# Two cross-attention layers, an MLP, then grouped-query cross-attention with layer norm

A Trainium2 kernel in raw Bass, and a series of changes to it. Each change is traced through the code, then its result is given.

The kernel runs two 16-head cross-attention layers and an MLP over eight batches, then a last cross-attention in which eight key/value heads each serve four query heads, and a closing layer norm. In that last part each batch's heads pass through a pipeline: the tensor engine computes scores and transposes probabilities, the vector engine adds the mask and takes row maxima, and the scalar engine applies the exponentials and copies out of PSUM. While one batch finishes, the next batch's input turn, keys, queries, values and four query pairs are slotted between the scores, sharing `b_ps` and `c_ps`. Scores alternate between `s_ps[0]` and `s_ps[1]`, and score number n waits on `rmax1` until the score two before it has been read. Hand-overs between engines use counting semaphores, most of them pre-raised by `CREDIT` so that early counts may be negative.

## The inputs

The reference program's inputs, by name, type and shape:

~~~text
x: float32 [8, 112, 512]
ctx_2048: float32 [8, 375, 512]
mask_Bx1xSxS2_ff0: float32 [8, 1, 112, 375]
L0_xattn_ln1_scale: float32 [512]
L0_xattn_ln1_offset: float32 [512]
L0_xattn_wq1: float32 [512, 2048]
L0_xattn_bq1: float32 [2048]
L0_xattn_wk1: float32 [512, 2048]
L0_xattn_bk1: float32 [2048]
L0_xattn_wv1: float32 [512, 2048]
L0_xattn_bv1: float32 [2048]
L0_xattn_wo1: float32 [2048, 512]
L0_xattn_bo1: float32 [512]
L0_xattn_bias_k1: float32 [1, 1, 16, 128]
L0_xattn_bias_v1: float32 [1, 1, 16, 128]
L0_xattn_ln2_scale: float32 [512]
L0_xattn_ln2_offset: float32 [512]
L0_xattn_wq2: float32 [512, 2048]
L0_xattn_bq2: float32 [2048]
L0_xattn_wk2: float32 [512, 2048]
L0_xattn_bk2: float32 [2048]
L0_xattn_wv2: float32 [512, 2048]
L0_xattn_bv2: float32 [2048]
L0_xattn_wo2: float32 [2048, 512]
L0_xattn_bo2: float32 [512]
L0_xattn_bias_k2: float32 [1, 1, 16, 128]
L0_xattn_bias_v2: float32 [1, 1, 16, 128]
L0_xattn_ln_mlp_scale: float32 [512]
L0_xattn_ln_mlp_offset: float32 [512]
L0_xattn_w_fc1: float32 [512, 2048]
L0_xattn_b_fc1: float32 [2048]
L0_xattn_w_fc2: float32 [2048, 512]
L0_xattn_b_fc2: float32 [512]
L1_xattn_Wq: float32 [512, 512]
L1_xattn_bq: float32 [512]
L1_xattn_Wk: float32 [512, 128]
L1_xattn_bk: float32 [128]
L1_xattn_Wv: float32 [512, 128]
L1_xattn_bv: float32 [128]
L1_xattn_Wo: float32 [512, 512]
L1_xattn_bo: float32 [512]
L1_xattn_gamma: float32 [512]
L1_xattn_beta: float32 [512]
~~~

## The kernel

This version passes the check below. Parts that the changes do not touch are left out, as marked.

~~~python
from contextlib import ExitStack
import numpy as np
import concourse.bass as bass
from concourse import mybir
from concourse.alu_op_type import AluOpType as ALU
F32 = mybir.dt.float32
F32R = mybir.dt.float32r
ACT = mybir.ActivationFunctionType
AX = mybir.AxisListType
P = 128
B, S, D = 8, 112, 512
T = 375
T1 = T + 1
C = D // P
LAYERS = 2
H, HD = 16, 128
G = 4
HG = H // G
TILES = [(0, 128), (128, 128), (256, T1 - 256)]
NT = len(TILES)
F = 2048
MG = F // D
FT = D // P
KV, HS = 8, 16
J = 4
PAIRS = KV // 2
ORDER = [2 * p + a for a in range(2) for p in range(PAIRS)]
PICK = 2 * HS + PAIRS * P
HB = B // 2
SETS = LAYERS * G
BODIES = SETS * B
MLP_BLOCK = SETS * 4
LAST_BLOCK = MLP_BLOCK + 2 * MG
# ... lines 34 to 36 left out
CREDIT = 8
FIRST = 0
LN_STEPS = 2 * B + 6
PASSES = ((0, 0), (0, 1), (1, 0))
P_BK, P_BIASK, P_LAYER = 0, H, 2 * H
P_NORM = LAYERS * P_LAYER
P_FC1 = P_NORM + 3 * 2 * C
P_BK1 = P_FC1 + F // P
P_ALL = P_BK1 + 1
def build(nc, x_d, ctx_d, mask_d, w_d, wkv_d, par_d, pick_d, rows_d, wrow_d, gb_d, out_d, stop_after=None):
    st = ExitStack()
    with st:
        def sb(name, shape, dt=F32):
            return st.enter_context(nc.sbuf_tensor(name, shape, dt))
        def sem(name):
            return st.enter_context(nc.semaphore(name))
        def f32(ap):
            return ap.bitcast(F32)
        bank = [st.enter_context(nc.psum_tensor(f"bank{i}", [P, 512], F32)) for i in range(8)]
# ... lines 56 to 101 left out
        VW = NT * KV * 2 * HS
        v_wide = v_all[:, 0:2 * VW].rearrange("p (s i k n) -> p s i k n", s=2, i=NT, k=KV)
        PT = NT * J * S
# ... lines 105 to 110 left out
        SLOT_FREE = (-1, 0, 0, 0, 0, 1, 1, 1)
        xb_sb = hT_flat[0:S, 2 * PT:2 * PT + D]
        k_rows = [raw[:, 2 * C * P + 2 * PT:2 * C * P + 2 * PT + T], hT_flat[:, 2 * PT + D:2 * PT + D + T]]
        pick_raw = hT_flat[:, 0:PICK]
        c_ps, t1_ps = bank[1], (t_ps, a_ps, bank[0])
        on_sb = sb("on_sb", [P, J * S])
        zsum1 = sb("zsum1", [S, 2, J, KV])
# ... lines 118 to 144 left out
        def credit(eng, sems):
            for s in sems.values():
                eng.sem_inc(s, CREDIT)
        def settle(eng):
            eng.sem_inc(waited, 1)
        def w_of(kind, lo):
            return w_split[:, kind, lo, :].rearrange("p (c n) -> p c n", c=4)
        WV, WQ, WK, WO = range(4)
        W1, W2 = 0, 1
        LQ, LO = 0, 1
# ... lines 155 to 157 left out
            def context(n, b, slot):
                sp.wait_ge(ctx_lo, n - 1 + CREDIT)
                sp.dma_start(ctx_raw[:, slot], ctx_d[b]).then_inc(ctx_loaded[slot], 16)
# ... lines 161 to 206 left out
            def keys_of(i):
                sp.wait_ge(k1_lo, i + 1 + CREDIT)
                for k in range(KV):
                    kv = ORDER[k]
                    sp.wait_ge(kh_out, KV * i + k - 1 + CREDIT)
                    for part in range(4):
                        first = kv % 2 * 4 * HS + part * HS
                        sp.dma_start(k_rows[k % 2][first:first + HS, :], f32(kh_s[kv * HS:(kv + 1) * HS, part % 2, 1:T1])
                                     ).then_inc(rows_loaded[k % 2], 16)
# ... lines 216 to 243 left out
            def add_bias_rows(times):
                pool.wait_ge(bo_loaded, (times + 1) * 16)
                for b in range(B):
                    pool.wait_ge(hn_out, times * B + b + 1 + CREDIT)
                    pool.tensor_tensor(x_sb[:, b, :], x_sb[:, b, :], bo_bc[:, :], ALU.add).then_inc(bo_add, 1)
            def body(n, bb, g):
                pool.wait_ge(v_out, NT * n + 1 + CREDIT)
                settle(pool)
                pool.tensor_copy(v_sb[0:1, bb, 0, :], wrow[0:1, 2, :]).then_inc(v_row, 1)
                for h in range(HG):
                    pool.wait_ge(s_mm, HG * n + h - 1 + CREDIT)
                    settle(pool)
                    pool.tensor_copy(kT_s[:, h % 2, :, 0:1], f32(kbias_s[:, :, bass.ds(g * HG + h, 1)])).then_inc(k_col, 1)
# ... lines 257 to 276 left out
            def take_x(b):
                pool.wait_ge(ht_mm, (LAYERS + 1) * B + b + CREDIT)
                settle(pool)
                pool.tensor_copy(xb_sb.unsqueeze(1), x_sb[:, bass.ds(b, 1), :]).then_inc(x_taken, 1)
                pool.tensor_tensor(x_sb[:, bass.ds(b, 1), :], x_sb[:, bass.ds(b, 1), :], bo_bc[:, :].unsqueeze(1),
                                   ALU.add).then_inc(bo_add, 1)
# ... lines 283 to 285 left out
            def context_lo(i, slot):
                pool.wait_ge(ctx_hi, BODIES + i + 1 + CREDIT)
                settle(pool)
                pool.tensor_tensor(ctx_s[:, slot, 1, :, 1:T1], ctx_raw[:, slot], f32(ctx_s[:, slot, 0, :, 1:T1]),
                                   ALU.subtract).then_inc(ctx_lo, 1)
# ... lines 291 to 316 left out
        def _(act):
            credit(act, by_act)
            act.wait_ge(par_loaded, 16)
            def split_block(kind, slot, loads, chunks=range(4)):
                act.wait_ge(w_loaded[slot], loads * 16)
                for c in chunks:
                    cols = slice(c * D, (c + 1) * D)
                    act.activation(w_split[:, kind, 0, cols], w_raw[:, slot, cols], ACT.Copy).then_inc(w_hi, 1)
            def split_context(n, slot, loads):
                act.wait_ge(ctx_loaded[slot], 16 * loads)
                act.wait_ge(k_mm, HG * (n - 1) + CREDIT)
                act.activation(ctx_s[:, slot, 0, :, 1:T1], ctx_raw[:, slot], ACT.Copy).then_inc(ctx_hi, 1)
            def split_h(n, b):
                act.wait_ge(q_mm, n + CREDIT)
                settle(act)
                act.activation(hb_s[:, 0], hT[:, :, b, :], ACT.Copy).then_inc(hb_hi, 1)
            def key_hi(n, h, lay, g):
                act.wait_ge(k_mm, HG * n + h + 1 + CREDIT)
                act.wait_ge(s_mm, HG * n + h - 1 + CREDIT)
                settle(act)
                act.activation(kT_s[:, h % 2, 0, 1:T1], k_ps[h % 2][:, 1:T1], ACT.Identity,
                               bias=par[:, bass.ds(lay * P_LAYER + P_BK + g * HG + h, 1)]).then_inc(k_hi, 1)
            def exps(n, h):
                act.wait_ge(max_done, HG * n + h + 1 + CREDIT)
                act.wait_ge(t_mm, HG * n + h - 1 + CREDIT)
                act.activation(p_sb[:, h % 2, 0:T1], s_ps[h % 2][0:S, 0:T1], ACT.Exp, bias=nmax[:, 0, h:h + 1],
                               accum_out=zsum[:, 0, h:h + 1]).then_inc(exp_done, 1)
            def probs_out(n, h):
                act.wait_ge(t_mm, HG * n + h + 1 + CREDIT)
                act.wait_ge(pv_mm, HG * n + h - 1 + CREDIT)
                act.activation(pT_sb[:, h % 2, :], t_ps[:, 0:NT * S], ACT.Copy).then_inc(pt_out, 1)
            def heads_hi(n):
                act.wait_ge(pv_mm, HG * (n + 1) + CREDIT)
                act.wait_ge(y_mm, n + CREDIT)
                act.activation(oT_s[:, 0], o_ps[:, 0:HG * S].rearrange("p (h q) -> p h q", h=HG),
                               ACT.Copy).then_inc(o_hi, 1)
            def queries_hi(n, bk, scale):
                act.wait_ge(qt_mm, n + 1 + CREDIT)
                act.activation(qT_s[:, 0], bk[:, 0:HG * S].rearrange("p (h q) -> p h q", h=HG), ACT.Copy,
                               scale=scale).then_inc(qt_hi, 1)
# ... lines 357 to 378 left out
            def norm(times):
                act.wait_ge(ln_step, LN_STEPS * times + 2 * B + 1 + CREDIT)
                act.activation(rstd[:, 1, :], rstd[:, 0, :], ACT.Sqrt).then_inc(root, 1)
# ... lines 382 to 447 left out
            def split_context1(i, slot, loads):
                act.wait_ge(ctx_loaded[slot], 16 * loads)
                act.wait_ge(kc_mm, i - 1 + CREDIT)
                act.activation(ctx_s[:, slot, 0, :, 1:T1], ctx_raw[:, slot], ACT.Copy).then_inc(ctx_hi, 1)
            def input_hi(i):
                act.wait_ge(ht_mm, (LAYERS + 1) * B + i + 1 + CREDIT)
                act.wait_ge(q_mm, BODIES + i + CREDIT)
                act.activation(hb_s[:, 0], b_ps[:, 0:C * S].rearrange("p (c q) -> p c q", c=C), ACT.Copy).then_inc(hb_hi, 1)
            def keys1_hi(i):
                act.wait_ge(kc_mm, i + 1 + CREDIT)
                act.wait_ge(kh_out, KV * i + CREDIT)
                act.activation(kh_s[:, 0, 1:T1], c_ps[:, 1:T1], ACT.Identity, bias=par[:, P_BK1:P_BK1 + 1]).then_inc(k1_hi, 1)
            def picked_out(i, c):
                act.wait_ge(pick_mm, PAIRS * i + c + 1 + CREDIT)
                if i is not FIRST:
                    act.wait_ge(s1_mm, J * (KV * (i - 1) + PAIRS + c + 1) + CREDIT)
                act.activation(qh_all[:, c], (b_ps, c_ps)[c % 2][:, 0:J * S].rearrange("p (j q) -> p j q", j=J), ACT.Copy).then_inc(qh_out, 1)
            def exps1(i, slot, k, js):
                act.wait_ge(nmax1, KV * i + k + 1 + CREDIT)
                for j in js:
                    p = p_sb[:, k % 2 * J + j, 0:T]
                    act.activation(p, p, ACT.Exp, bias=nmax[:, k % 2, j:j + 1],
                                   accum_out=zsum1[:, slot, j, ORDER[k]:ORDER[k] + 1]).then_inc(exp1, 1)
            def probs1_out(i, slot, k, t):
                if t == 0:
                    act.wait_ge(pv1_mm, 2 * i + SLOT_FREE[k] + CREDIT)
                act.wait_ge(t1_mm, NT * (KV * i + k) + t + 1 + CREDIT)
                act.activation(pT1[slot][k][:, t, :], t1_ps[t][:, 0:J * S], ACT.Copy).then_inc(pt1_out, 1)
            def sums_wide(i, slot, last):
                act.wait_ge(z1_inv, i + 1 + CREDIT)
                act.wait_ge(qt_mm, BODIES + i + (1 if last else 2) + CREDIT)
                act.activation(rz_wide, zsum1[:, slot].unsqueeze(3).broadcast_to([S, J, KV, HS]), ACT.Copy).then_inc(z_wide, 1)
            def sums_out(i):
                act.wait_ge(z_mm, i + 1 + CREDIT)
                act.wait_ge(o_lo, BODIES + i + CREDIT)
                act.activation(on_sb[:, :], b_ps[:, 0:J * S], ACT.Copy).then_inc(z_out, 1)
            def heads1_hi(i):
                act.wait_ge(o_norm, i + 1 + CREDIT)
                act.wait_ge(y_mm, BODIES + i + CREDIT)
                act.activation(oT_s[:, 0], on_sb[:, :].rearrange("p (j q) -> p j q", j=J), ACT.Copy).then_inc(o_hi, 1)
            def step(i, slot, k, late=None, soon=None, following=True):
                e = (i, slot, k + 1) if k + 1 < KV else (i + 1, 1 - slot, 0)
                probs1_out(i, slot, k, 0)
                if following:
                    exps1(*e, range(0, 1))
                if late:
                    late()
                probs1_out(i, slot, k, 2)
                if following:
                    exps1(*e, range(1, 4))
                if soon:
                    soon()
            def body1(i, slot, loads, last):
                if last:
                    for k in range(2, KV):
                        step(i, slot, k, following=k + 1 < KV)
                    sums_wide(i, slot, last)
                    sums_out(i)
                    heads1_hi(i)
                    return
                step(i, slot, 2, late=lambda: input_hi(i + 1))
                step(i, slot, 3, late=lambda: keys1_hi(i + 1))
                if loads is not None:
                    split_context1(i + 2, slot, loads)
                step(i, slot, 4, late=lambda: queries_hi(BODIES + i + 1, b_ps, SCALE1))
                step(i, slot, 5, soon=lambda: picked_out(i + 1, 0))
                step(i, slot, 6, soon=lambda: picked_out(i + 1, 1))
                step(i, slot, 7, late=lambda: sums_wide(i, slot, last), soon=lambda: picked_out(i + 1, 2))
                picked_out(i + 1, 3)
                step(i + 1, 1 - slot, 0, late=lambda: sums_out(i))
                heads1_hi(i)
                step(i + 1, 1 - slot, 1)
            input_hi(0)
            split_context1(1, 1, BODIES // 2 + 1)
            keys1_hi(0)
            queries_hi(BODIES, b_ps, SCALE1)
            for c in range(PAIRS):
                picked_out(FIRST, c)
            exps1(0, 0, 0, range(J))
            step(0, 0, 0)
            step(0, 0, 1)
            with act.Fori(0, B // 2 - 1) as t:
                for bb in range(2):
                    body1(2 * t + bb, bb, BODIES // 2 + t + 2, False)
            for bb in range(2):
                body1(B - 2 + bb, bb, None, bb == 1)
            norm(LAYERS + 1)
        @block.tensor
        def _(pe):
            credit(pe, by_pe)
            pe.wait_ge(consts, 5)
            def product(out, pairs, part=None):
                for i in part or range(len(pairs)):
                    l, r = pairs[i]
                    for k, (a, b) in enumerate(PASSES):
                        mm = pe.matmul(out, l(a), r(b), start=(i == 0 and k == 0),
                                       stop=(i == len(pairs) - 1 and k == len(PASSES) - 1))
                return mm
            def values(n, i, slot, w, part=None):
                first, rows = TILES[i]
                if i == 0:
                    pe.wait_ge(ctx_lo, n + 1 + CREDIT)
                    pe.wait_ge(w_lo, 16 * w + 4 + CREDIT)
                out = (a_ps, b_ps, a_ps)[i]
                if i == 2 and (part is None or 0 in part):
                    pe.wait_ge(v_out, NT * n + 1 + CREDIT)
                mm = product(out[0:rows, :], [
                    (lambda l, c=c: ctx_s[:, slot, l, c, first:first + rows], lambda l, c=c: w_of(WV, l)[:, c, :])
                    for c in range(C)], part)
                if part is None or C - 1 in part:
                    mm.then_inc(v_mm, 1)
            def queries(n, kind):
                pe.wait_ge(hb_lo, n + 1 + CREDIT)
                product(a_ps[0:S, :], [(lambda l, c=c: hb_s[:, l, c, :], lambda l, c=c: w_of(kind, l)[:, c, :])
                                       for c in range(C)]).then_inc(q_mm, 1)
            def queries_turn(n, out):
                pe.wait_ge(q_out, n + 1 + CREDIT)
                for h in range(HG):
                    mm = pe.transpose(out[:, h * S:(h + 1) * S], q_sb[:, h * P:(h + 1) * P], ident[0:S, 0:S])
                mm.then_inc(qt_mm, 1)
            def keys(n, h, slot):
                pe.wait_ge(k_lo, HG * n + h - 1 + CREDIT)
                product(k_ps[h % 2][:, 0:T1], [
                    (lambda l, c=c: w_of(WK, l)[:, c, h * P:(h + 1) * P], lambda l, c=c: ctx_s[:, slot, l, c, :])
                    for c in range(C)]).then_inc(k_mm, 1)
            def scores(n, h):
                pe.wait_ge(qt_lo, n + 1 + CREDIT)
                pe.wait_ge(k_lo, HG * n + h + 1 + CREDIT)
                pe.wait_ge(k_col, HG * n + h + 1 + CREDIT)
                pe.wait_ge(exp_done, HG * n + h - 1 + CREDIT)
                product(s_ps[h % 2][0:S, 0:T1], [(lambda l: qT_s[:, l, h, :], lambda l: kT_s[:, h % 2, l, :])]).then_inc(s_mm, 1)
            def probs_turn(n, h):
                pe.wait_ge(p_norm, HG * n + h + 1 + CREDIT)
                pe.wait_ge(pt_out, HG * n + h + CREDIT)
                for t in range(NT):
                    mm = pe.transpose(t_ps[:, t * S:(t + 1) * S], p_sb[:, h % 2, t * P:(t + 1) * P], ident[0:S, 0:S])
                mm.then_inc(t_mm, 1)
# ... lines 585 to 594 left out
            def project(n, kind, bk=b_ps):
                pe.wait_ge(o_lo, n + 1 + CREDIT)
                product(bk[0:S, :], [(lambda l, h=h: oT_s[:, l, h, :], lambda l, h=h: w_of(kind, l)[:, h, :])
                                       for h in range(HG)]).then_inc(y_mm, 1)
            def body(n, bb, w, last):
# ... lines 600 to 663 left out
            with pe.Fori(0, MG) as m:
                pe.wait_ge(w_lo, 4 * (MLP_BLOCK + 2 * m + 1) + CREDIT)
                for half in range(2):
                    for f in range(FT):
# ... lines 668 to 672 left out
                        product(bank[k % 4][:, 0:HB * S], [
                            (lambda l, c=c: w_of(W1, l)[:, c, f * P:(f + 1) * P], lambda l, c=c: hm_s[:, l, c, cols])
                            for c in range(C)]).then_inc(fc1_mm, 1)
                pe.wait_ge(w_lo, 4 * (MLP_BLOCK + 2 * m + 2) + CREDIT)
                for b in range(B):
                    pe.wait_ge(g_lo, 2 * FT * m + (FT if b < HB else 2 * FT) + CREDIT)
                    pe.wait_ge(m_add, B * m + b - 1 + CREDIT)
                    product(bank[4 + b % 2][0:S, :], [
                        (lambda l, f=f: g_s[:, l, f, b * S:(b + 1) * S], lambda l, f=f: w_of(W2, l)[:, f, :])
                        for f in range(FT)]).then_inc(fc2_mm, 1)
            pe.wait_ge(ht_even, B * C // 2 * (LAYERS + 1) + CREDIT)
            pe.wait_ge(ht_odd, B * C // 2 * (LAYERS + 1) + CREDIT)
            def input_turn(i):
                pe.wait_ge(x_taken, i + 1 + CREDIT)
                pe.wait_ge(z_out, i - 1 + CREDIT)
                for c in range(C):
                    mm = pe.transpose(b_ps[:, c * S:(c + 1) * S], xb_sb[:, c * P:(c + 1) * P], ident[0:S, 0:S])
                mm.then_inc(ht_mm, 1)
            def keys1(i, slot):
                pe.wait_ge(y_add, BODIES + i - 1 + CREDIT)
                pe.wait_ge(ctx_lo, BODIES + i + 1 + CREDIT)
                product(c_ps[:, 0:T1], [(lambda l, c=c: wk1_s[:, l, c, :], lambda l, c=c: ctx_s[:, slot, l, c, :])
                                        for c in range(C)]).then_inc(kc_mm, 1)
            def queries1(i):
                pe.wait_ge(hb_lo, BODIES + i + 1 + CREDIT)
                product(b_ps[0:S, :], [(lambda l, c=c: hb_s[:, l, c, :], lambda l, c=c: w_of(LQ, l)[:, c, :])
                                       for c in range(C)]).then_inc(q_mm, 1)
            def values1(i, slot, loads):
                pe.wait_ge(k1_lo, i + 1 + CREDIT)
                pe.wait_ge(ctx_loaded[slot], 16 * loads)
                for t in range(NT):
                    rows = P if t < NT - 1 else T - (NT - 1) * P
                    for c in range(C):
                        mm = pe.matmul(c_ps[0:rows, t * P:(t + 1) * P], ctx_raw[:, slot, c, t * P:t * P + rows],
                                       wkv_raw[:, 1, c, :], start=(c == 0), stop=(c == C - 1))
                mm.then_inc(vc_mm, 1)
            def pick_pair(i, c):
                if c == 0:
                    pe.wait_ge(qt_lo, BODIES + i + 1 + CREDIT)
                if c == 1:
                    pe.wait_ge(vc_out, i + 1 + CREDIT)
                if c >= 2:
                    pe.wait_ge(qh_out, PAIRS * i + c - 1 + CREDIT)
                for l in range(2):
                    first = c * P + 2 * HS * (1 - l)
                    mm = pe.matmul((b_ps, c_ps)[c % 2][:, 0:J * S], pick[:, first:first + P],
                                   qT_s[:, l, :, :].rearrange("p j q -> p (j q)"), start=(l == 0), stop=(l == 1))
                mm.then_inc(pick_mm, 1)
            def scores1(i, k, js):
                kv = ORDER[k]
                pe.wait_ge(qh_out, PAIRS * i + kv // 2 + 1 + CREDIT)
                pe.wait_ge(kh_out, KV * i + k + 1 + CREDIT)
                for j in js:
                    pe.wait_ge(rmax1, J * (KV * i + k) + j - 1 + CREDIT)
                    pe.matmul(s_ps[j % 2][0:S, 0:T1], qh_all[:, kv // 2, j, :], kh_all[:, kv, :],
                              start=True, stop=True).then_inc(s1_mm, 1)
            def probs1_turn(i, k):
                pe.wait_ge(exp1, J * (KV * i + k + 1) + CREDIT)
                for t in range(NT):
                    if t == 1:
                        pe.wait_ge(pt1_odd, KV * i + k + CREDIT)
                    else:
                        pe.wait_ge(pt1_out, 2 * (KV * i + k) + t // 2 - 1 + CREDIT)
                    for j in range(J):
                        mm = pe.transpose(t1_ps[t][:, j * S:(j + 1) * S],
                                          p_sb[:, k % 2 * J + j, t * P:(t + 1) * P], ident[0:S, 0:S])
                    mm.then_inc(t1_mm, 1)
            def heads1_out(i, slot, half):
                if half == 0:
                    pe.wait_ge(vc_out, i + 1 + CREDIT)
                    pe.wait_ge(o_norm, i + CREDIT)
                pe.wait_ge(pt1_out, 2 * (KV * i + PAIRS * (half + 1)) + CREDIT)
                pe.wait_ge(pt1_odd, KV * i + PAIRS * (half + 1) + CREDIT)
                for t in range(NT):
                    rows = P if t < NT - 1 else T - (NT - 1) * P
                    for c in range(PAIRS):
                        k = PAIRS * half + c
                        mm = pe.matmul(o_ps[2 * HS * c:2 * HS * (c + 1), 0:J * S], v_wide[0:rows, slot, t, ORDER[k], :],
                                       pT1[slot][k][0:rows, t, :], start=(half == 0 and t == 0), stop=(half == 1 and t == NT - 1))
                mm.then_inc(pv1_mm, 1)
            def sums_turn(i):
                pe.wait_ge(z_wide, i + 1 + CREDIT)
                for j in range(J):
                    mm = pe.transpose(b_ps[:, j * S:(j + 1) * S], q_sb[:, j * P:(j + 1) * P], ident[0:S, 0:S])
                mm.then_inc(z_mm, 1)
            def body1(i, slot, loads, last):
                probs1_turn(i, 2)
                scores1(i, 4, range(0, 2))
                if not last:
                    input_turn(i + 1)
                scores1(i, 4, range(2, 3))
                if not last:
                    keys1(i + 1, 1 - slot)
                scores1(i, 4, range(3, 4))
                probs1_turn(i, 3)
                scores1(i, 5, range(0, 2))
                if not last:
                    queries1(i + 1)
                scores1(i, 5, range(2, 4))
                probs1_turn(i, 4)
                scores1(i, 6, range(0, 2))
                if not last:
                    queries_turn(BODIES + i + 1, b_ps)
                scores1(i, 6, range(2, 3))
                heads1_out(i, slot, 0)
                scores1(i, 6, range(3, 4))
                probs1_turn(i, 5)
                scores1(i, 7, range(0, 2))
                if not last:
                    pick_pair(i + 1, 0)
                scores1(i, 7, range(2, 4))
                if not last:
                    values1(i + 1, 1 - slot, loads)
                probs1_turn(i, 6)
                if not last:
                    scores1(i + 1, 0, range(0, 2))
                    scores1(i + 1, 0, range(2, 3))
                    pick_pair(i + 1, 1)
                    scores1(i + 1, 0, range(3, 4))
                probs1_turn(i, 7)
                if not last:
                    scores1(i + 1, 1, range(0, 2))
                    pick_pair(i + 1, 2)
                    scores1(i + 1, 1, range(2, 3))
                    pick_pair(i + 1, 3)
                    scores1(i + 1, 1, range(3, 4))
                    probs1_turn(i + 1, 0)
                    scores1(i + 1, 2, range(0, 2))
                    pe.wait_ge(qh_out, PAIRS * (i + 1) + 3 + CREDIT)
                sums_turn(i)
                heads1_out(i, slot, 1)
                if not last:
                    scores1(i + 1, 2, range(2, 4))
                    probs1_turn(i + 1, 1)
                    scores1(i + 1, 3, range(0, 2))
                    pe.wait_ge(qh_out, PAIRS * (i + 2) + CREDIT)
                project(BODIES + i, LO, c_ps)
                if not last:
                    scores1(i + 1, 3, range(2, 4))
            pe.wait_ge(m_add, B * MG + CREDIT)
            input_turn(0)
            pe.wait_ge(w_lo, 4 * (LAST_BLOCK + 2) + 1 + CREDIT)
            keys1(0, 0)
            queries1(0)
            pe.wait_ge(wkv_loaded, 16)
            values1(0, 0, BODIES // 2 + 1)
            queries_turn(BODIES, b_ps)
            pe.wait_ge(pick_out, 1 + CREDIT)
            for c in range(PAIRS):
                pick_pair(0, c)
            scores1(0, 0, range(J))
            scores1(0, 1, range(J))
            pe.wait_ge(wide_zero, 2 + 2 * J + CREDIT)
            for k in range(2):
                probs1_turn(0, k)
                scores1(0, k + 2, range(J))
            with pe.Fori(0, B // 2 - 1) as t:
                for bb in range(2):
                    body1(2 * t + bb, bb, BODIES // 2 + t + 1 + bb, False)
            for bb in range(2):
                body1(B - 2 + bb, bb, BODIES // 2 + B // 2, bb == 1)
        @block.vector
        def _(dve):
            credit(dve, by_dve)
            dve.wait_ge(par_loaded, 16)
            def low(out_hi, out_lo, full, s_hi, count, s_lo):
                dve.wait_ge(s_hi, count + CREDIT)
                dve.tensor_tensor(out_lo, full, f32(out_hi), ALU.subtract).then_inc(s_lo, 1)
            def split_block(kind, slot, blocks, chunks=range(4)):
                for c in chunks:
                    cols = slice(c * D, (c + 1) * D)
                    low(w_split[:, kind, 0, cols], w_split[:, kind, 1, cols], w_raw[:, slot, cols], w_hi, 4 * blocks + c + 1, w_lo)
            def split_context(n, slot):
                low(ctx_s[:, slot, 0, :, 1:T1], ctx_s[:, slot, 1, :, 1:T1], ctx_raw[:, slot], ctx_hi, n + 1, ctx_lo)
            def split_h(n, b):
                low(hb_s[:, 0], hb_s[:, 1], hT[:, :, b, :], hb_hi, n + 1, hb_lo)
            def add_out(n, b, bk=b_ps):
                dve.wait_ge(y_mm, n + 1 + CREDIT)
                dve.tensor_tensor(x_sb[:, b, :], x_sb[:, b, :], bk[0:S, :], ALU.add).then_inc(y_add, 1)
            def queries_out(n, bk=a_ps):
                dve.wait_ge(q_mm, n + 1 + CREDIT)
                dve.tensor_tensor(q_sb[:, :], bk[0:S, :], wrow[0:S, 0, :], ALU.add).then_inc(q_out, 1)
            def queries_lo(n, bk, scale):
                dve.wait_ge(qt_hi, n + 1 + CREDIT)
                dve.scalar_tensor_tensor(qT_s[:, 1], bk[:, 0:HG * S].rearrange("p (h q) -> p h q", h=HG), scale,
                                         f32(qT_s[:, 0]), ALU.mult, ALU.subtract).then_inc(qt_lo, 1)
            def value_out(n, i, slot):
                dve.wait_ge(v_mm, NT * n + i + 1 + CREDIT)
                if i == 0:
                    dve.wait_ge(pv_mm, HG * (n - 1) + CREDIT)
                rows = TILES[i][1]
                dve.tensor_tensor(v_sb[0:rows, slot, i, :], (a_ps, b_ps, a_ps)[i][0:rows, :], wrow[0:rows, 1, :],
                                  ALU.add).then_inc(v_out, 1)
            def key_lo(n, h, lay, g):
                dve.wait_ge(k_hi, HG * n + h + 1 + CREDIT)
                dve.scalar_tensor_tensor(kT_s[:, h % 2, 1, 1:T1], k_ps[h % 2][:, 1:T1],
                                         par[:, bass.ds(lay * P_LAYER + P_BK + g * HG + h, 1)],
                                         f32(kT_s[:, h % 2, 0, 1:T1]), ALU.add, ALU.subtract).then_inc(k_lo, 1)
            def row_max(n, h):
                dve.wait_ge(s_mm, HG * n + h + 1 + CREDIT)
                dve.tensor_reduce(nmax[:, 0, h:h + 1], s_ps[h % 2][0:S, 0:T1], AX.X, ALU.max, negate=True).then_inc(max_done, 1)
            def normalise(n, h):
                dve.wait_ge(exp_done, HG * n + h + 1 + CREDIT)
                dve.reciprocal(rz[:, 0, h:h + 1], zsum[:, 0, h:h + 1]).then_inc(z_inv, 1)
                dve.wait_ge(z_inv, HG * n + h + 1 + CREDIT)
                dve.tensor_scalar(p_sb[:, h % 2, 0:T1], p_sb[:, h % 2, 0:T1], rz[:, 0, h:h + 1], None,
                                  ALU.mult).then_inc(p_norm, 1)
            def heads_lo(n):
                dve.wait_ge(o_hi, n + 1 + CREDIT)
                dve.tensor_tensor(oT_s[:, 1], o_ps[:, 0:HG * S].rearrange("p (h q) -> p h q", h=HG), f32(oT_s[:, 0]),
                                  ALU.subtract).then_inc(o_lo, 1)
            def body(n, bb, b, lay, g, w, last):
# ... lines 885 to 910 left out
                else:
                    split_block(WQ, 1, 4 * w + 5)
                add_out(n, b)
            def norm(times, eps, first_batch_wait=None):
                base = LN_STEPS * times
# ... lines 916 to 935 left out
            def normed(times, b):
                dve.wait_ge(ht_mm, times * B + b - 1 + CREDIT)
                dve.tensor_scalar(hn[:, b % 2, :], x_sb[:, b, :], mv[:, b, 0:1], rstd[:, 2, b:b + 1],
                                  ALU.subtract, ALU.mult).then_inc(hn_out, 1)
            def input_odd(times, b, par_at):
                dve.wait_ge(ht_mm, times * B + b + 1 + CREDIT)
                for c in range(C):
                    cols = b_ps[:, c * S:(c + 1) * S]
                    if par_at is None:
                        dve.tensor_copy(hT[:, c, b, :], cols).then_inc(ht_odd, 1)
                    else:
                        dve.tensor_scalar(hT[:, c, b, :], cols, par[:, bass.ds(par_at + c, 1)],
                                          par[:, bass.ds(par_at + C + c, 1)], ALU.mult, ALU.add).then_inc(ht_odd, 1)
            def input_norm(times, par_at):
                norm(times, EPS0)
                for b in range(B):
                    normed(times, b)
                    if b % 2 == 0 and b:
                        input_odd(times, b - 1, par_at)
                input_odd(times, B - 1, par_at)
# ... lines 956 to 1007 left out
            def values1_out(i, slot):
                dve.wait_ge(vc_mm, i + 1 + CREDIT)
                dve.wait_ge(pv1_mm, 2 * i - 2 + CREDIT)
                for t in range(NT):
                    rows = P if t < NT - 1 else T - (NT - 1) * P
                    for a in range(2):
                        dst = v_wide[0:rows, slot, t, a::2, a * HS:(a + 1) * HS]
                        src = c_ps[0:rows, t * P:(t + 1) * P].rearrange("p (c n) -> p c n", c=PAIRS)
                        bias = wrow[0:rows, 1, 0:P].rearrange("p (c n) -> p c n", c=PAIRS)
                        ins = dve.tensor_tensor(dst, src[:, :, a * HS:(a + 1) * HS], bias[:, :, a * HS:(a + 1) * HS], ALU.add)
                ins.then_inc(vc_out, 1)
            def input_lo(i):
                low(hb_s[:, 0], hb_s[:, 1], b_ps[:, 0:C * S].rearrange("p (c q) -> p c q", c=C), hb_hi, BODIES + i + 1, hb_lo)
            def keys1_lo(i):
                dve.wait_ge(k1_hi, i + 1 + CREDIT)
                dve.scalar_tensor_tensor(kh_s[:, 1, 1:T1], c_ps[:, 1:T1], par[:, P_BK1:P_BK1 + 1],
                                         f32(kh_s[:, 0, 1:T1]), ALU.add, ALU.subtract).then_inc(k1_lo, 1)
            def masked(i, slot, k, js=range(J)):
                dve.wait_ge(t1_mm, NT * (KV * i + k - 1) + CREDIT)
                for j in js:
                    dve.wait_ge(s1_mm, J * (KV * i + k) + j + 1 + CREDIT)
                    settle(dve)
                    dve.tensor_tensor_reduce(p_sb[:, k % 2 * J + j, 0:T], s_ps[j % 2][0:S, 1:T1],
                                             mask_sb[:, slot, :], 1.0, -3.4e38, ALU.add, ALU.max,
                                             rmax[:, k % 2, j:j + 1]).then_inc(rmax1, 1)
                if js[-1] == J - 1:
                    dve.wait_ge(rmax1, J * (KV * i + k + 1) + CREDIT)
                    dve.tensor_scalar(nmax[:, k % 2, :], rmax[:, k % 2, :], -1.0, None, ALU.mult).then_inc(nmax1, 1)
            def probs1_odd(i, slot, k):
                dve.wait_ge(pv1_mm, 2 * i + SLOT_FREE[k] + CREDIT)
                dve.wait_ge(t1_mm, NT * (KV * i + k) + 2 + CREDIT)
                dve.tensor_copy(pT1[slot][k][:, 1, :], t1_ps[1][:, 0:J * S]).then_inc(pt1_odd, 1)
            def sums_inverse(i, slot):
                dve.wait_ge(exp1, J * KV * (i + 1) + CREDIT)
                dve.reciprocal(zsum1[:, slot], zsum1[:, slot]).then_inc(z1_inv, 1)
            def heads1_norm(i):
                dve.wait_ge(z_out, i + 1 + CREDIT)
                dve.wait_ge(pv1_mm, 2 * (i + 1) + CREDIT)
                dve.tensor_tensor(on_sb[:, :], o_ps[:, 0:J * S], on_sb[:, :], ALU.mult).then_inc(o_norm, 1)
            def heads1_lo(i):
                low(oT_s[:, 0], oT_s[:, 1], on_sb[:, :].rearrange("p (j q) -> p j q", j=J), o_hi, BODIES + i + 1, o_lo)
            def step(i, slot, k, late=None, soon=None, following=True):
                m = (i, slot, k + 2) if k + 2 < KV else (i + 1, 1 - slot, k + 2 - KV)
                if following:
                    masked(*m, range(0, 2))
                probs1_odd(i, slot, k)
                if late:
                    late()
                if following:
                    masked(*m, range(2, 4))
                if soon:
                    soon()
            def body1(i, slot, loads, last):
                if last:
                    for k in range(2, KV):
                        if k == 7:
                            sums_inverse(i, slot)
                        step(i, slot, k, following=k + 2 < KV)
                    heads1_norm(i)
                    heads1_lo(i)
                    dve.wait_ge(bo_add, B * (LAYERS + 1) + i + 1 + CREDIT)
                    add_out(BODIES + i, i, c_ps)
                    return
                step(i, slot, 2, soon=lambda: input_lo(i + 1))
                step(i, slot, 3, late=lambda: keys1_lo(i + 1), soon=lambda: queries_out(BODIES + i + 1, b_ps))
                step(i, slot, 4, soon=lambda: queries_lo(BODIES + i + 1, b_ps, SCALE1))
                step(i, slot, 5, soon=lambda: values1_out(i + 1, 1 - slot))
                dve.wait_ge(mask_loaded[1 - slot], 16 * B // 2 if loads is None else 16 * (loads - 1 + slot))
                step(i, slot, 6)
                sums_inverse(i, slot)
                step(i, slot, 7)
                step(i + 1, 1 - slot, 0, late=lambda: heads1_norm(i), soon=lambda: heads1_lo(i))
                dve.wait_ge(bo_add, B * (LAYERS + 1) + i + 1 + CREDIT)
                step(i + 1, 1 - slot, 1, late=lambda: add_out(BODIES + i, i, c_ps))
            input_lo(0)
            keys1_lo(0)
            dve.wait_ge(wrow_loaded, 16 * (SETS + 1))
            queries_out(BODIES, b_ps)
            dve.wait_ge(wide_zero, 2 + CREDIT)
            values1_out(0, 0)
            queries_lo(BODIES, b_ps, SCALE1)
            dve.wait_ge(mask_loaded[0], 16)
            masked(0, 0, 0)
            masked(0, 0, 1)
            step(0, 0, 0)
            step(0, 0, 1)
            with dve.Fori(0, B // 2 - 1) as t:
                for bb in range(2):
                    body1(2 * t + bb, bb, t + 2, False)
            for bb in range(2):
                body1(B - 2 + bb, bb, None, bb == 1)
            dve.wait_ge(y_add, BODIES + B + CREDIT)
            norm(LAYERS + 1, EPS1)
            dve.wait_ge(gb_loaded, 16)
            for b in range(B):
                dve.tensor_scalar(x_sb[:, b, :], x_sb[:, b, :], mv[:, b, 0:1], rstd[:, 2, b:b + 1],
                                  ALU.subtract, ALU.mult).then_inc(m_add, 1)
                dve.wait_ge(m_add, B * MG + 2 * b + 1 + CREDIT)
                dve.tensor_tensor(x_sb[:, b, :], x_sb[:, b, :], gb[:, 0, :], ALU.mult).then_inc(m_add, 1)
                dve.wait_ge(m_add, B * MG + 2 * b + 2 + CREDIT)
                dve.tensor_tensor(x_sb[:, b, :], x_sb[:, b, :], gb[:, 1, :], ALU.add).then_inc(fin, 1)
def lay_out(a):
    f = {k: np.asarray(v) for k, v in a.items()}
    def w_in(w):
        return w.reshape(C, P, -1).transpose(1, 0, 2).reshape(P, -1)
    L = lambda name, i: f[f"L0_xattn_{name}{i + 1}"]
    blocks = []
    for i in range(LAYERS):
        for g in range(G):
            cols = slice(g * D, (g + 1) * D)
            blocks += [w_in(L(n, i)[:, cols]) for n in ("wv", "wq", "wk")] + [w_in(L("wo", i)[cols, :])]
    for m in range(MG):
        cols = slice(m * D, (m + 1) * D)
        blocks += [w_in(f["L0_xattn_w_fc1"][:, cols]), w_in(f["L0_xattn_w_fc2"][cols, :])]
    by_j = lambda v: v.reshape(v.shape[:-1] + (KV, J, HS)).swapaxes(-3, -2).reshape(v.shape)
    blocks += [w_in(by_j(f["L1_xattn_Wq"])), w_in(by_j(f["L1_xattn_Wo"].T).T)]
    wkv = np.concatenate([w_in(f["L1_xattn_Wk"]), w_in(f["L1_xattn_Wv"])], axis=1)
    col = lambda v: v.reshape(-1, P).T
    par = []
    for i in range(LAYERS):
        par += [col(L("bk", i)), col(L("bias_k", i))]
    for s, o in (("ln1_scale", "ln1_offset"), ("ln2_scale", "ln2_offset"), ("ln_mlp_scale", "ln_mlp_offset")):
        par += [col(f["L0_xattn_" + s]), col(f["L0_xattn_" + o])]
    par += [col(f["L0_xattn_b_fc1"]), col(f["L1_xattn_bk"])]
    pick = np.zeros((PAIRS, 2, HS, PICK), np.float32)
    for c in range(PAIRS):
        for a in range(2):
            for part in range(2):
                for d in range(HS):
                    pick[c, a, d, 2 * HS + c * P + a * 4 * HS + part * HS + d] = 1
    rows = np.stack([L("bo", 0), L("bo", 1), f["L0_xattn_b_fc2"], f["L1_xattn_bo"]])
    wrow = [np.stack([L(n, i).reshape(-1)[g * D:(g + 1) * D] for n in ("bq", "bv", "bias_v")])
            for i in range(LAYERS) for g in range(G)]
    last = np.zeros((3, D), np.float32)
    last[0] = by_j(f["L1_xattn_bq"])
    last[1, 0:KV * HS] = f["L1_xattn_bv"]
    ctx = f["ctx_2048"].reshape(B, T, C, P).transpose(0, 3, 2, 1)
    return {
# ... lines 1146 to 1150 left out
def kernel(**inputs):
    import concourse.bacc as bacc
    from concourse.bass_utils import run_bass_kernel_spmd
    nc = bacc.Bacc("TRN2", target_bir_lowering=False, num_devices=1)
    arrays = {f"in_{k}": np.ascontiguousarray(v) for k, v in lay_out(inputs).items()}
    args = [nc.dram_tensor(k, v.shape, mybir.dt.from_np(v.dtype), kind="ExternalInput").ap() for k, v in arrays.items()]
    out = nc.dram_tensor("out", (B, S, D), F32, kind="ExternalOutput").ap()
    build(nc, *args, out)
    r = run_bass_kernel_spmd(nc, [arrays], core_ids=[0])
    return r.results[0]["out"]
~~~

## The check

Each version is built for the chip and then run in the instruction-level simulator with its race detector on. The run must end, and the outputs must be finite and agree with the reference within bounds. A version can fail by a data race (a PSUM bank conflict among them), a semaphore race, a deadlock, NaN or inf, wrong values, a read of memory that it has not written, or a refusal by the build. The simulator fills memory that was never written with NaN and refuses most reads of bytes that still belong to an earlier tile.

## Change 1, to the kernel above

~~~diff
--- before.py
+++ after.py
@@ -511,9 +511,8 @@
                     split_context1(i + 2, slot, loads)
                 step(i, slot, 4, late=lambda: queries_hi(BODIES + i + 1, b_ps, SCALE1))
                 step(i, slot, 5, soon=lambda: picked_out(i + 1, 0))
-                step(i, slot, 6, soon=lambda: picked_out(i + 1, 1))
-                step(i, slot, 7, late=lambda: sums_wide(i, slot, last), soon=lambda: picked_out(i + 1, 2))
-                picked_out(i + 1, 3)
+                step(i, slot, 6, late=lambda: picked_out(i + 1, 1), soon=lambda: picked_out(i + 1, 2))
+                step(i, slot, 7, late=lambda: sums_wide(i, slot, last), soon=lambda: picked_out(i + 1, 3))
                 step(i + 1, 1 - slot, 0, late=lambda: sums_out(i))
                 heads1_hi(i)
                 step(i + 1, 1 - slot, 1)
~~~

On the scalar engine, `body1` now runs `picked_out(i + 1, 1)` midway through step 6, `picked_out(i + 1, 2)` at its end and `picked_out(i + 1, 3)` at the end of step 7. Two things are to be checked: whether the tensor engine can raise `pick_mm` for each pair without anything the scalar engine issues later, and whether `qh_all[:, c]` is rewritten only after its last reading score.

Counts leave out `CREDIT`. Pair 1 stands behind `scores1(i + 1, 0, range(2, 3))`, which needs the first maximum of that head. The vector engine takes it at the start of its step 6, after `probs1_turn(i, 6)`. That turn and head 0's scores use `exps1` of head 6, the `probs1_out` copies of head 5 and pair 0's copy, all from the scalar engine's step 5. Pair 2 stands behind `probs1_turn(i, 7)` and two scores of head 1. They need head 7's exponentials, both `probs1_out` calls of head 6 and pair 1's copy, and all precede `picked_out(i + 1, 2)` in step 6. Pair 3 adds one maximum of head 1, taken after `sums_inverse`, which waits for those same exponentials. No pair needs later scalar work.

`ORDER[k] // 2` is 0, 1, 2, 3, 0, 1, 2, 3, so `qh_all[:, c]` is read by heads c and c + 4. `picked_out(i + 1, c)` waits for `s1_mm` at 4 * (8 * i + 5 + c), which includes head c + 4's fourth score. Every rewrite follows its last reader.

Verdict: it passes the check.

Result: the version passed the check.

## Change 2, to the kernel above

~~~diff
--- before.py
+++ after.py
@@ -804,7 +804,7 @@
                 if not last:
                     scores1(i + 1, 2, range(2, 4))
                     probs1_turn(i + 1, 1)
-                    scores1(i + 1, 3, range(0, 2))
+                    scores1(i + 1, 3, range(0, 3))
                     pe.wait_ge(qh_out, PAIRS * (i + 2) + CREDIT)
                 project(BODIES + i, LO, c_ps)
                 if not last:
~~~

In the tensor engine's `body1`, the scores of head 3 issued before `project` become `range(0, 3)`, while the call after it stays `range(2, 4)`. Two things are to be checked: whether `s1_mm` rises exactly once for each score that `masked` counts, and whether the `rmax1` wait of `scores1(i + 1, 3, range(0, 3))` can be met before `add_out` waits for `y_mm`.

Counts leave out `CREDIT`; take `i = 0`. Before head 3 of batch 1, `s1_mm` stands at 32 + 12 = 44. The first call raises it to 45, 46 and 47 for j = 0, 1, 2. The call after `project` issues j = 2 again, then j = 3, for 48 and 49. `masked` counts four scores, and at j = 2 it waits for 47, which the first copy already gives.

In the first call, j = 2 waits for `rmax1` at 45. The first `masked` call of the step reaches 46 ahead of `add_out`, so this wait is met and `project` raises `y_mm`.

After `add_out`, `masked` at j = 2 reads `s_ps[0]`. The repeated score, next behind `project`, writes `s_ps[0]` too, and its own wait is again 45, not the 47 that would follow that read. Nothing orders the two accesses on partitions 0 to 111 of one bank, which the Trainium skill's PSUM page forbids between two engines. The surplus count would also release `masked` at j = 3 too early, but that instruction comes later.

Verdict: it fails with a data race.

Result: the version failed with a data race.

~~~text
PsumBankConflict: PSUM bank conflict (core 0): DVE READ(bank2) and the earlier PE WRITE(bank2) both use PSUM bank 2, partitions 0-31, and nothing orders them: the earlier instruction is PE instruction #10648 and engine DVE is only synchronized with PE instructions through #10647. Two engines may not access one 2048-byte PSUM bank within the same 32-partition quadrant at the same time, reads included and whether or not their bytes overlap (here partitions 0-111 on PE and 0-111 on DVE): the bank is one single-ported RAM per partition and the hardware does not arbitrate. On trn2 the NEFF runs to completion and NRT reports TRAINIUM_NC_ERROR_TYPE_PSUM_COLLISION (NRT_EXEC_COMPLETED_WITH_ERR, code 1004), a colliding read can return corrupted data and a colliding Activation or DVE write is mostly dropped; measured for every pairing of a PE write, an Activation read or write and a DVE read or write in one block, clean across quadrants and across banks. Order the two with a semaphore wait, or put them on different banks. (neuron-cc's scheduler fences such pairs, in a pass concourse does not run; Tile serializes the accesses to each PSUM bank.)
[cut]
~~~

## Change 3, on top of change 1

~~~diff
--- before.py
+++ after.py
@@ -779,22 +779,22 @@
                 scores1(i, 7, range(0, 2))
                 if not last:
                     pick_pair(i + 1, 0)
-                scores1(i, 7, range(2, 4))
+                scores1(i, 7, range(2, 3))
                 if not last:
                     values1(i + 1, 1 - slot, loads)
+                scores1(i, 7, range(3, 4))
                 probs1_turn(i, 6)
                 if not last:
                     scores1(i + 1, 0, range(0, 2))
+                    pick_pair(i + 1, 1)
                     scores1(i + 1, 0, range(2, 3))
-                    pick_pair(i + 1, 1)
+                    pick_pair(i + 1, 2)
                     scores1(i + 1, 0, range(3, 4))
                 probs1_turn(i, 7)
                 if not last:
                     scores1(i + 1, 1, range(0, 2))
-                    pick_pair(i + 1, 2)
-                    scores1(i + 1, 1, range(2, 3))
                     pick_pair(i + 1, 3)
-                    scores1(i + 1, 1, range(3, 4))
+                    scores1(i + 1, 1, range(2, 4))
                     probs1_turn(i + 1, 0)
                     scores1(i + 1, 2, range(0, 2))
                     pe.wait_ge(qh_out, PAIRS * (i + 1) + 3 + CREDIT)
@@ -803,11 +803,11 @@
                 if not last:
                     scores1(i + 1, 2, range(2, 4))
                     probs1_turn(i + 1, 1)
-                    scores1(i + 1, 3, range(0, 2))
+                    scores1(i + 1, 3, range(0, 3))
                     pe.wait_ge(qh_out, PAIRS * (i + 2) + CREDIT)
                 project(BODIES + i, LO, c_ps)
                 if not last:
-                    scores1(i + 1, 3, range(2, 4))
+                    scores1(i + 1, 3, range(3, 4))
             pe.wait_ge(m_add, B * MG + CREDIT)
             input_turn(0)
             pe.wait_ge(w_lo, 4 * (LAST_BLOCK + 2) + 1 + CREDIT)
@@ -1076,8 +1076,9 @@
                 sums_inverse(i, slot)
                 step(i, slot, 7)
                 step(i + 1, 1 - slot, 0, late=lambda: heads1_norm(i), soon=lambda: heads1_lo(i))
+                step(i + 1, 1 - slot, 1)
                 dve.wait_ge(bo_add, B * (LAYERS + 1) + i + 1 + CREDIT)
-                step(i + 1, 1 - slot, 1, late=lambda: add_out(BODIES + i, i, c_ps))
+                add_out(BODIES + i, i, c_ps)
             input_lo(0)
             keys1_lo(0)
             dve.wait_ge(wrow_loaded, 16 * (SETS + 1))
~~~

The tensor engine's `body1` issues later pairs and a third head-3 score earlier and one head-7 score after `values1`, and the vector engine's `add_out` follows the whole of step 1. Two things are to be checked: whether `project`, `scores1(i + 1, 3, range(3, 4))`, `masked` and `add_out` wait without a cycle, and whether each `pick_pair` overwrites `b_ps` or `c_ps` only after its last reader.

Counts leave out `CREDIT`; N is 32 * (i + 1). `project` waits for `qh_out` at 4 * (i + 2), pair 3's copy in the scalar engine's step 7, and for `o_lo` from `heads1_lo(i)`, which ends the vector engine's step 0. Neither belongs to step 1. Ahead of `project`, j = 2 of head 3 needs `rmax1` at N + 13; behind it, j = 3 needs N + 14. Both come from the first `masked` call of step 1, fed by j = 0 and 1. The second call waits for `s1_mm` at N + 15 and N + 16, then `add_out` for `y_mm`. Each wait points to work already released, so there is no cycle. Head 7's j = 3, behind `values1`, needs `rmax1` at N - 2, from the first `masked` call of the vector engine's step 5, ahead of `values1_out`.

`b_ps`: pair 0 waits for `qt_lo`, raised by `queries_lo` after `queries_hi`; pair 2 waits for `qh_out` at 4 * (i + 1) + 1, pair 0's copy. `c_ps`: pair 1 waits for `vc_out` at i + 2, raised by `values1_out`; pair 3 waits for `qh_out` at 4 * (i + 1) + 2, pair 1's copy in step 6. Each overwrite follows its last reader.

Verdict: it passes the check.

Result: the version passed the check.

## Change 4, on top of change 3

~~~diff
--- before.py
+++ after.py
@@ -511,8 +511,9 @@
                     split_context1(i + 2, slot, loads)
                 step(i, slot, 4, late=lambda: queries_hi(BODIES + i + 1, b_ps, SCALE1))
                 step(i, slot, 5, soon=lambda: picked_out(i + 1, 0))
-                step(i, slot, 6, late=lambda: picked_out(i + 1, 1), soon=lambda: picked_out(i + 1, 2))
-                step(i, slot, 7, late=lambda: sums_wide(i, slot, last), soon=lambda: picked_out(i + 1, 3))
+                step(i, slot, 6, soon=lambda: picked_out(i + 1, 1))
+                step(i, slot, 7, late=lambda: sums_wide(i, slot, last), soon=lambda: picked_out(i + 1, 2))
+                picked_out(i + 1, 3)
                 step(i + 1, 1 - slot, 0, late=lambda: sums_out(i))
                 heads1_hi(i)
                 step(i + 1, 1 - slot, 1)
~~~

On the scalar engine, `picked_out` for pairs 1 and 2 moves to the ends of steps 6 and 7, and pair 3 follows step 7. Two things are to be checked: whether the `qh_out` wait in `pick_pair(i + 1, 3)` is met by a copy needing no later tensor-engine work, and whether `b_ps` keeps pair 2 until `picked_out(i + 1, 2)` has read it.

Counts leave out `CREDIT`. `pick_pair(i + 1, 3)` waits for `qh_out` at 4 * (i + 1) + 2, which `picked_out(i + 1, 1)` raises at the end of step 6. That copy needs `pick_mm` at 4 * (i + 1) + 2, from pair 1, issued right after `scores1(i + 1, 0, range(0, 2))`, and `s1_mm` at 4 * (8 * i + 6), heads up to 5. The rest of step 6 needs `probs1_turn(i, 6)`, `heads1_out(i, slot, 0)` and, for the maxima of head 7, that head's scores. All of this stands ahead of pair 3 on the tensor engine. `scores1(i + 1, 1, range(0, 2))`, just before pair 3, already waits for the same copy. The wait is met without later work.

Pair 2 lies in `b_ps` from before `scores1(i + 1, 0, range(3, 4))`. Pair 3 goes to `c_ps`, and the next writer of `b_ps` in `body1` is `sums_turn(i)`. In front of it stands `pe.wait_ge(qh_out, PAIRS * (i + 1) + 3 + CREDIT)`, reached only by `picked_out(i + 1, 2)`. That copy ends step 7, whose other waits are for `heads1_out(i, slot, 0)`, `queries_turn`, head 7's turn, head 0's maxima and `sums_inverse`, none of them behind this wait.

Verdict: it passes the check.

Result: the version passed the check.

## Change 5, on top of change 3

~~~diff
--- before.py
+++ after.py
@@ -1076,9 +1076,8 @@
                 sums_inverse(i, slot)
                 step(i, slot, 7)
                 step(i + 1, 1 - slot, 0, late=lambda: heads1_norm(i), soon=lambda: heads1_lo(i))
-                step(i + 1, 1 - slot, 1)
                 dve.wait_ge(bo_add, B * (LAYERS + 1) + i + 1 + CREDIT)
-                add_out(BODIES + i, i, c_ps)
+                step(i + 1, 1 - slot, 1, late=lambda: add_out(BODIES + i, i, c_ps))
             input_lo(0)
             keys1_lo(0)
             dve.wait_ge(wrow_loaded, 16 * (SETS + 1))
~~~

On the vector engine, `add_out` moves back inside `step(i + 1, 1 - slot, 1)`, between its two `masked` calls, and the `bo_add` wait precedes that step. Two things are to be checked: whether `project` can raise `y_mm` with only the first `masked` call of that step done, and whether the `bo_add` count is reached without work that waits on this step.

Counts leave out `CREDIT`; N is 32 * (i + 1). On the tensor engine `project` stands behind `scores1(i + 1, 3, range(0, 3))`, whose j = 2 waits for `rmax1` at N + 13. The first `masked` call of the step waits for `s1_mm` at N + 13 and N + 14, that is j = 0 and 1, and raises `rmax1` to N + 14. `project` itself waits for `qh_out` at 4 * (i + 2), from the scalar engine's step 7, and for `o_lo` from `heads1_lo(i)` in the step before. So `y_mm` rises with only that call done. The second `masked` call then needs N + 15, already given, and N + 16 from `scores1(i + 1, 3, range(3, 4))`, whose `rmax1` wait is N + 14.

The `bo_add` wait is for 24 + i + 1, whose last unit comes from `take_x(i)`. There the addition follows the copy that raises `x_taken`, with no wait between them. `input_turn(i)` waited for that `x_taken` before batch i's queries were formed, so the addition depends on nothing in this step.

Verdict: it passes the check.

Result: the version passed the check.

## Change 6, to the kernel above

~~~diff
--- before.py
+++ after.py
@@ -808,7 +808,7 @@
                     pe.wait_ge(qh_out, PAIRS * (i + 2) + CREDIT)
                 project(BODIES + i, LO, c_ps)
                 if not last:
-                    scores1(i + 1, 3, range(2, 4))
+                    scores1(i + 1, 3, range(3, 4))
             pe.wait_ge(m_add, B * MG + CREDIT)
             input_turn(0)
             pe.wait_ge(w_lo, 4 * (LAST_BLOCK + 2) + 1 + CREDIT)
~~~

In the tensor engine's `body1`, the head-3 scores issued after `project` become `range(3, 4)`, while the call before it stays `range(0, 2)`. Two things are to be checked: whether `s1_mm` reaches every count that `masked(i + 1, 1 - slot, 3)` waits for, and whether the `rmax1` wait for `j = 3` in `scores1` is met by maxima the vector engine can already produce.

Counts leave out `CREDIT`. The two calls issue j = 0, 1 and 3, three increments of `s1_mm`, while `masked` waits for four counts. For `i = 0`, `s1_mm` goes from 44 to 46, and j = 3 finds `rmax1` at the 46 it needs and makes 47. `masked` at j = 2 passes on that 47, reading `s_ps[0]` with j = 0's score in it. At j = 3 it needs 48, which the first score of head 4 supplies in the next `body1`. From here `s1_mm` is one short, and each maximum starts only after the following score.

For `i = 1`, head 3 of batch 2 issues j = 0 and 1, and `s1_mm` is 77. `masked` at j = 0 takes 77 and leaves `rmax1` at 77; at j = 1 it waits for 78. The tensor engine finishes `project` and reaches j = 3, which waits for `rmax1` at 64 + 12 + 3 - 1 = 78, the increment of that same `masked` at j = 1. Its 78th `s1_mm` count is the waiting score. The circle closes before the wrong j = 2 values could be compared.

Verdict: it deadlocks.

Result: the version deadlocked.

~~~text
DeadlockException: Deadlock detected!
simulate(): machine quiescent with 8 timeline(s) still parked — deadlock:
  Core 0: DVE waits for PE, PE waits for DVE.
  The program has branches, so an instruction said to be still to come may never run.
  Core 0: DVE is stuck at I-7608 (EventSemaphore, just before kernel.py:1030): s1_mm (Sem131) is 85 and must be >= 86. PE I-4198 (Matmult, kernel.py:727) adds 1 on each pass of its loop, and PE is stuck in that loop at I-5256; 108 more instructions would add to it.
  Core 0: PE is stuck at I-5256 (Matmult, kernel.py:727): rmax1 (Sem176) is 85 and must be >= 86. DVE I-8336 (ISA, kernel.py:1030) adds 1 on each pass of its loop, and DVE is stuck in that loop at I-7608; 111 more instructions would add to it.
[cut]
~~~
